# A change to a kernel

A Trainium2 kernel in Tile for eight cores. Each change is traced through the code before it is run; then its result is given, and at the end why.

## The inputs

From the reference program:

~~~python
kernel_name = 'mk_rec_standalone_d1_rec_r8_242de6'
_drawn_inputs = setup_float32
def setup_float32(seed: int=0):
    np.random.seed(seed)
    _w = jnp.asarray
    def _rec_inputs():
        import jax
        import jax.numpy as jnp
        _rk = jax.random.key(0)
        r_x = -0.000718957 + 1.00057 * jax.random.normal(jax.random.fold_in(_rk, 1), (512, 40, 32), jnp.float32)
        return r_x
    r_x = _rec_inputs()
    def _L0_rec_setup():
        import jax, jax.numpy as jnp
        import numpy as np
        B, F0, D = (256, 40, 32)
        LAYER0, LAYER1 = (128, 128)
        key = jax.random.key(0)
        k1, k2, k3 = jax.random.split(key, 3)
        x = jax.random.normal(k1, (B, F0, D), dtype=jnp.float32)
        W0 = jax.random.normal(k2, (F0, F0, LAYER0), dtype=jnp.float32) * 0.05
        b0 = jnp.zeros((LAYER0,), dtype=jnp.float32)
        W1 = jax.random.normal(k3, (F0, LAYER0 // 2, LAYER1), dtype=jnp.float32) * 0.05
        b1 = jnp.zeros((LAYER1,), dtype=jnp.float32)
        return {'x': x, 'W0': W0, 'b0': b0, 'W1': W1, 'b1': b1}
    _L0_rec_all = _L0_rec_setup()
    _L0_rec_in = {k: v for k, v in _L0_rec_all.items() if k in ('W0', 'b0', 'W1', 'b1')}
    del _L0_rec_all
    return {'r_x': r_x, 'L0_rec_W0': _L0_rec_in['W0'], 'L0_rec_b0': _L0_rec_in['b0'], 'L0_rec_W1': _L0_rec_in['W1'], 'L0_rec_b1': _L0_rec_in['b1']}
def setup_float32(seed=0):
    import zlib
    import numpy as np
    out = dict(_drawn_inputs(seed))
    spreads = {'L0_rec_b0': (0.0, 0.312), 'L0_rec_b1': (0.0, 0.1)}
    factors = {}
    for name, (base, spread) in spreads.items():
        noise = np.random.default_rng([zlib.crc32(name.encode()), seed]).standard_normal(out[name].shape)
        drawn = base * np.exp(spread * noise) if base else spread * noise
        out[name] = jnp.asarray(drawn.astype(out[name].dtype))
    for name, factor in factors.items():
        out[name] = (out[name] * factor).astype(out[name].dtype)
    return out
def setup_inputs():
    return {k: jnp.asarray(v).astype(jnp.bfloat16) for k, v in setup_float32(0).items()}
~~~

## The kernel

This version passes the check below.

~~~python
from contextlib import ExitStack
import numpy as np
import ml_dtypes
from concourse import bass, mybir
BF = mybir.dt.bfloat16
F32 = mybir.dt.float32
ACTF = mybir.ActivationFunctionType
ALU = mybir.AluOpType
AX = mybir.AxisListType
F, D, R = 40, 32, 128
NB = 64
CHUNKS = [8, 8, 16, 16, 16]
STARTS = [sum(CHUNKS[:c]) for c in range(len(CHUNKS))]
SPREAD = "PDDDD"
ORDER = """
    S:00 S:01 S:02 q:00 q:02 W:3 S:10 q:10 W:2 S:11 L0:00 q:01 q:11 S:03 L0:01 S:12 q:03 L0:02 q:12 L0:03 S:13 r0:0
    W:1 S:20 q:13 S:21 R0:02 q:20 L0:10 h:01 L0:11 q:21 hc:012 L0:12 L0:13 h:00 r0:1 S:22 hc:002 S:23 q:22 L0:20 R0:12
    p:00 L0:21 q:23 L0:22 p:01 L0:23 p:02 S:30 r0:2 S:31 p:03 S:32 q:30 L1:00 R0:22 L1:01 p:04 q:31 S:33 L0:30 q:33
    L0:31 q:32 p:10 L1:02 p:11 L1:03 p:12 L0:32 p:13 L0:33 L1:04 r0:3 p:14 S:40 r1:0 S:41 R0:32 q:40 S:42 L1:10 R1:02
    p:20 q:41 L1:11 S:43 L0:40 q:42 p:21 L1:12 q:43 L1:13 p:22 L1:14 L0:41 r1:1 p:23 L0:42 L0:43 L1:20 p:24 r0:4
    L1:21 p:30 L1:22 R1:11 p:31 L1:23 p:32 L1:24 p:33 L1:30 r1:2 p:34 L1:31 p:40 L1:32 L1:33 p:41 L1:34 R1:21 p:42
    L1:40 r1:3 R0:41 L1:41 R1:32 p:43 L1:42 p:44 L1:43 L1:44 r1:4
""".split()
NT = 7
SW = (1, 3, 5, 7)
KR = 120
GD = (1, 8, 15)
GN = (7, 7, 6)
def input_shard_spec():
    return {"r_x": (("core_a", "core_b", "hbm"), None, None)}
def _pairs():
    rows = {}
    for g in range(3):
        for t in range(GN[g]):
            for p in range(39):
                rows[t, 40 * g + p] = divmod(41 * p + GD[g] + t, 40)
    for i in range(F):
        rows[6, 80 + i] = (i, i)
    assert len({frozenset(r) for r in rows.values()}) == 820
    return rows
def _consts():
    sel = np.zeros((104, 4, 128), np.float32)
    cd = np.zeros((128, NT, 56), np.float32)
    for (t, p), (i, j) in _pairs().items():
        base = 64 * (t % 2)
        sel[base + i, t // 2, p] = 1.0
        sel[base + j, t // 2, p] = 1.0
        if i == j:
            cd[p, t, 16 + i] = 2.0
        else:
            cd[p, t, 16 + i] = -1.0
            cd[p, t, 16 + j] = -1.0
    for p in range(64, 80):
        cd[p, 6, p - 64] = 1.0
    selh = np.zeros((64, 4, 128), np.float32)
    for p in range(128):
        for J in range(4):
            selh[4 * (p % 16) + J, J, p] = 1.0
    ident = np.eye(128, dtype=np.float32)
    bf = ml_dtypes.bfloat16
    first = np.zeros((128, 128), np.float32)
    first[0] = 1.0
    over_d = np.zeros((128, CHUNKS[-1] // 4, CHUNKS[-1]), np.float32)
    for k in range(CHUNKS[-1] // 4):
        for p in range(128):
            over_d[p, k, 4 * k + p // D] = 1.0
    return (sel.astype(bf).reshape(104, -1),
            np.concatenate([cd.reshape(128, -1), ident], 1).astype(bf),
            selh.astype(bf).reshape(64, -1),
            np.concatenate([first, over_d.reshape(128, -1)], 1).astype(bf))
def _ap(t, offset, dims):
    return bass.AP(tensor=t.tensor, offset=t.offset + offset, ap=[list(d) for d in dims])
def kernel(tc, ins, outs):
    nc = tc.nc
    x, w0, b0, w1, b1 = (ins[k][:] for k in ("r_x", "L0_rec_W0", "L0_rec_b0", "L0_rec_W1", "L0_rec_b1"))
    out = outs[0][:, :].rearrange("(r p) f -> p r f", r=8)
    c_sel, c_rest, c_selh, c_tail = _consts()
    d_sel = nc.inline_tensor(c_sel, name="c_sel")
    d_rest = nc.inline_tensor(c_rest, name="c_rest")
    d_selh = nc.inline_tensor(c_selh, name="c_selh")
    d_tail = nc.inline_tensor(c_tail, name="c_tail")
    NC = len(CHUNKS)
    ncol = [nb * D for nb in CHUNKS]
    colsl = [slice(s * D, (s + nb) * D) for s, nb in zip(STARTS, CHUNKS)]
    bsl = [slice(s, s + nb) for s, nb in zip(STARTS, CHUNKS)]
    rw = lambda r: r * R
    U0, U1 = 6, 19
    with (
        tc.sbuf_pool(name="const", bufs=1) as cp,
        tc.sbuf_pool(name="work", bufs=2) as wp,
        tc.tile_pool(name="scr", bufs=1, space=bass.MemoryType.DRAM) as dp,
        tc.psum_pool(name="ps_a", bufs=3) as pa,
        tc.psum_pool(name="ps_b", bufs=1) as pb,
        ExitStack() as late,
    ):
        xd = [dp.tile([F, n], BF, name=f"xd{c}") for c, n in enumerate(ncol)]
        wd = dp.tile([20 * (U0 + U1), R], BF, name="wd")
        sel = cp.tile([104, 4, 128], BF, name="sel")
        rest = cp.tile([128, NT * 56 + 128], BF, name="rest")
        cd = rest[:, 0:NT * 56].rearrange("p (t m) -> p t m", t=NT)
        ident = rest[:, NT * 56:]
        selh = cp.tile([64, 4, 128], BF, name="selh")
        groups = [[0, 1], [2], list(range(3, NC))]
        gcol = [slice(colsl[g[0]].start, colsl[g[-1]].stop) for g in groups]
        xt = [cp.tile([104, g.stop - g.start], BF, name=f"xt{k}") for k, g in enumerate(gcol)]
        wn = cp.tile([KR, NT, 128], BF, name="wn")
        wt = cp.tile([KR, NT, 128], BF, name="wt")
        v = cp.tile([KR, NT, 128], BF, name="v")
        w1s = [cp.tile([128, 4, 128], BF, name=f"w1s{i}") for i in range(5)]
        bias_b = cp.tile([128, 2], BF, name="bias_b")
        bias = cp.tile([128, 2], F32, name="bias")
        xa = [cp.tile([128, 5, n], BF, name=f"xa{c}") for c, n in enumerate(ncol)]
        ysum0 = cp.tile([128, NB], BF, name="ysum0")
        ysum1 = cp.tile([128, NB], BF, name="ysum1")
        junk = cp.tile([128, 256], BF, name="junk")
        scrap = cp.tile([128, D], BF, name="scrap")
        tiny = cp.tile([128, 2], BF, name="tiny")
        b1row = cp.tile([128, 128], BF, name="b1row")
        tail = cp.tile([128, 128 + CHUNKS[-1] * CHUNKS[-1] // 4], BF, name="tail")
        over_d = tail[:, 128:].rearrange("p (k m) -> p k m", m=CHUNKS[-1])
        def xcols(c):
            g = min(max(c - 1, 0), 2)
            return xt[g], slice(colsl[c].start - gcol[g].start, colsl[c].stop - gcol[g].start)
        late.enter_context(tc.manual_schedule())
        def load_x(e, g, part):
            lo, hi = (STARTS[groups[g][0]], STARTS[groups[g][-1]] + CHUNKS[groups[g][-1]])
            e.dma_start(out=xt[g][part:part + F, :].rearrange("p (b d) -> p b d", d=D),
                        in_=_ap(x, lo * F * D, [[D, F], [F * D, hi - lo], [1, D]]))
        def load_xd(e, c):
            e.dma_start(out=xd[c][:].rearrange("i (b d) -> i b d", d=D),
                        in_=_ap(x, STARTS[c] * F * D, [[D, F], [F * D, CHUNKS[c]], [1, D]]))
        def load_xa(e, c):
            e.dma_start(out=xa[c][:].rearrange("p i n -> p (i n)"),
                        in_=xd[c][:].rearrange("(a i) n -> a (i n)", i=5)[:, None, :].to_broadcast([8, 16, 5 * ncol[c]]))
        def upper(e, g):
            e.dma_start(out=wn[40 * g:40 * g + 39, 0:GN[g], :].rearrange("p t s -> p (t s)"),
                        in_=_ap(w0, rw(GD[g]), [[rw(41), 39], [1, rw(GN[g])]]))
        def lower(e, g):
            n = 40 - GD[g] - GN[g] + 1
            e.dma_start(out=wt[40 * g:40 * g + n, 0:GN[g], :],
                        in_=_ap(w0, rw(40 * GD[g]), [[rw(41), n], [rw(40), GN[g]], [1, R]]))
        def lower_wrapped(e, g):
            n = 40 - GD[g] - GN[g] + 1
            e.dma_start(out=wt[40 * g + n:40 * g + 39, 0:GN[g], :],
                        in_=_ap(wd[:], rw(20 * (n + GD[g] - 40 + U0) + 20 - GD[g]), [[rw(20), 39 - n], [rw(19), GN[g]], [1, R]]))
        def load_w1(e, i):
            e.dma_start(out=w1s[i][:].rearrange("p j s -> p (j s)"),
                        in_=_ap(w1, rw(64 * i), [[rw(320), 8], [rw(4), 16], [1, 4 * R]]))
        sp_, ac, po = nc.sync, nc.scalar, nc.gpsimd
        nc.vector.memset(tiny[:], 0.0)
        nc.vector.memset(wn[:], 0.0)
        nc.vector.memset(xt[0][32:64, :], 0.0)
        nc.vector.memset(junk[:], 0.0)
        nc.vector.memset(wt[:], 0.0)
        nc.vector.memset(xt[1][32:64, :], 0.0)
        nc.vector.memset(xt[2][32:64, :], 0.0)
        nc.vector.memset(b1row[:], 0.0)
        half = rw(10)
        for e, u, lo, hi in ((sp_, U1, 21, U0), (ac, U0, 1620 - 41 * U0, 0)):
            e.dma_start(out=_ap(wd[:], rw(20 * hi), [[2 * half, u], [half, 2], [1, half]]),
                        in_=_ap(w0, rw(lo), [[rw(41), u], [half, 2], [1, half]]))
        nc.scalar.activation(tiny[:, 0:1], tiny[:, 1:2], ACTF.Square)
        load_x(sp_, 0, 0)
        ac.dma_start(out=sel[:].rearrange("p t m -> p (t m)"), in_=d_sel[:, :])
        load_x(sp_, 0, 64)
        upper(po, 0)
        upper(po, 1)
        upper(po, 2)
        po.dma_start(out=wn[80:120, 6, :], in_=_ap(w0, 0, [[rw(41), 40], [1, R]]))
        lower(ac, 1)
        lower(sp_, 0)
        lower(po, 2)
        lower_wrapped(sp_, 0)
        lower_wrapped(ac, 2)
        lower_wrapped(sp_, 1)
        sp_.dma_start(out=rest[:], in_=d_rest[:, :])
        load_xd(po, 0)
        load_x(sp_, 1, 0)
        load_x(sp_, 1, 64)
        with nc.allow_non_contiguous_dma(reason="biases"):
            po.dma_start(out=bias_b[:, 0:1], in_=_ap(b0, 0, [[1, 128], [1, 1]]))
        load_xd(po, 1)
        sp_.dma_start(out=selh[:].rearrange("p j m -> p (j m)"), in_=d_selh[:, :])
        load_xa(sp_, 0)
        load_w1(po, 0)
        load_w1(sp_, 1)
        load_w1(po, 2)
        load_xa(sp_, 1)
        load_w1(po, 3)
        load_w1(po, 4)
        load_x(sp_, 2, 0)
        load_x(sp_, 2, 64)
        for c in range(2, NC):
            load_xd(po, c)
        with nc.allow_non_contiguous_dma(reason="biases"):
            po.dma_start(out=bias_b[:, 1:2], in_=_ap(b1, 0, [[1, 128], [1, 1]]))
        po.dma_start(out=b1row[0:1, :], in_=_ap(b1, 0, [[128, 1], [1, 128]]))
        po.dma_start(out=tail[:], in_=d_tail[:, :])
        z, z1, r0, h0, h1, hr, sps = {}, {}, {}, {}, {}, {}, {}
        def sums(c, k):
            if k == 0:
                z[c] = wp.tile([128, NT, ncol[c]], BF, name="z", bufs=3)
            xs, cs = xcols(c)
            sps[c, k] = pa.tile([128, 2, 512], F32, name="sp", tag="sp")
            for t in range(2 * k, min(2 * k + 2, NT)):
                part = slice(64 * (t % 2), 64 * (t % 2) + F) if t < 6 else slice(0, 104)
                nc.tensor.matmul(sps[c, k][:, t % 2, :ncol[c]], lhsT=sel[part, k, :],
                                 rhs=xs[part, cs], start=True, stop=True)
        def squares(c, k):
            m = min(2, NT - 2 * k)
            nc.scalar.activation(z[c][:, 2 * k:2 * k + m, :], sps[c, k][:, 0:m, :ncol[c]], ACTF.Square)
        def layer0(c, k):
            if k == 0:
                h0[c] = pb.tile([128, 512], F32, name="h0", tag="h0")
            for t in range(2 * k, min(2 * k + 2, NT)):
                nc.tensor.matmul(h0[c][:, :ncol[c]], lhsT=v[:, t, :], rhs=z[c][0:KR, t, :], start=t == 0, stop=t == NT - 1)
        def relu0(c):
            r0[c] = wp.tile([128, ncol[c]], BF, name="r0", bufs=3)
            nc.scalar.activation(r0[c][:], h0[c][:, :ncol[c]], ACTF.Relu, bias=bias[:, 0:1], scale=0.5)
        def spread_mm(c, k):
            n = ncol[c]
            if c not in hr:
                hr[c] = wp.tile([128, 4, n], BF, name="hr", bufs=3)
            ps = pa.tile([128, 2, 512], F32, name="sp", tag="sp")[:, :, :n]
            sps[c, "h", k] = ps
            for q in range(2):
                nc.tensor.matmul(ps[:, q, :], lhsT=selh[:, 2 * k + q, :], rhs=r0[c][0:64, :], start=True, stop=True)
        def spread_cp(c, k, e):
            (e.copy if e is nc.scalar else e.tensor_copy)(hr[c][:, 2 * k:2 * k + 2, :], sps[c, "h", k])
        def spread_dma(c):
            hr[c] = wp.tile([128, 4, ncol[c]], BF, name="hr", bufs=3)
            for a in range(8):
                (nc.gpsimd if a in SW else nc.sync).dma_start(out=hr[c][16 * a:16 * a + 16, :, :], in_=r0[c][0:64, :])
        def reduce_d(dst, src, e):
            with nc.allow_low_precision("sums are accumulated in fp32 and rounded once"):
                if e == 1:
                    for b in range(src.shape[1] // D):
                        nc.scalar.activation(scrap[128 - src.shape[0]:, :], src[:, b * D:(b + 1) * D], ACTF.Copy, accum_out=dst[:, b:b + 1])
                    return
                nc.vector.tensor_reduce(dst, src.rearrange("p (b d) -> p b d", d=D), axis=AX.X, op=ALU.add)
        def red0(c, e):
            reduce_d(ysum0[64:128, bsl[c]], r0[c][64:128, :], e)
        def product(c, i):
            n = ncol[c]
            z1[c, i] = wp.tile([128, 4, n], BF, name="z1", bufs=8)
            nc.vector.tensor_mul(z1[c, i][:], hr[c][:], xa[c][:, i, None, :].to_broadcast([128, 4, n]))
        def layer1(c, i):
            n = ncol[c]
            if i == 0:
                if c == NC - 2:
                    h1[c] = pa.tile([128, 2, 512], F32, name="sp", tag="sp")[:, 0, :]
                else:
                    h1[c] = pb.tile([128, 512], F32, name="h1", tag="h1")[:]
            if c == NC - 1:
                layer1_rows(c, i)
                return
            for J in range(4):
                nc.tensor.matmul(h1[c][:, :n], lhsT=w1s[i][:, J, :], rhs=z1[c, i][:, J, :], start=(i, J) == (0, 0), stop=(i, J) == (4, 3))
        def layer1_rows(c, i):
            for k in range(ncol[c] // 128):
                ps = h1[c][:, 128 * k:128 * (k + 1)]
                if i == 0:
                    nc.tensor.matmul(ps, lhsT=tail[:, 0:128], rhs=b1row[:, :], start=k == 0, stop=False)
                for J in range(4):
                    nc.tensor.matmul(ps, lhsT=z1[c, i][:, J, 128 * k:128 * (k + 1)], rhs=w1s[i][:, J, :], start=False, stop=(i, J, k) == (4, 3, ncol[c] // 128 - 1))
        def relu1(c):
            n = ncol[c]
            r0[c, 1] = wp.tile([128, n], BF, name="r1")
            if c < NC - 1:
                nc.scalar.activation(r0[c, 1][:], h1[c][:, :n], ACTF.Relu, bias=bias[:, 1:2])
            else:
                nc.scalar.activation(r0[c, 1][:, 0:n // 2], h1[c][:, 0:n // 2], ACTF.Relu)
                nc.vector.tensor_scalar_max(r0[c, 1][:, n // 2:n], h1[c][:, n // 2:n], 0.0)
        def red1(c, e):
            reduce_d(ysum1[:, bsl[c]], r0[c, 1][:], e)
        def direct0(yp, lo, hi):
            nc.tensor.matmul(yp[:, 0:64], lhsT=ysum0[64:128, lo:hi], rhs=ident[64:128, 64:128], start=True, stop=True)
        def send(k):
            cc.remote_dma_broadcast_einops(every[k][:], mine[k][:], remote_sem=cc.sems[k], repeat="R p f -> S p R f")
        def send_most():
            n = STARTS[NC - 1]
            yp = pa.tile([128, 2, 512], F32, name="sp", tag="sp")[0:n, 0, 0:192]
            direct0(yp, 0, n)
            nc.tensor.matmul(yp[:, 64:192], lhsT=ysum1[:, 0:n], rhs=ident[:, :], start=True, stop=True)
            nc.scalar.copy(mine[0][:], yp)
            send(0)
        def last_direct():
            yl = pb.tile([128, 512], F32, name="h0", tag="h0")[0:CHUNKS[-1], 0:192]
            direct0(yl, STARTS[NC - 1], NB)
            nc.scalar.copy(mine[1][:, 0:64], yl[:, 0:64])
            return yl
        def send_last(yl):
            c = NC - 1
            nk = ncol[c] // 128
            for k in range(nk):
                nc.tensor.matmul(yl[:, 64:192], lhsT=over_d[:, k, :], rhs=r0[c, 1][:, 128 * k:128 * (k + 1)], start=k == 0, stop=k == nk - 1)
            nc.vector.tensor_copy(mine[1][:, 64:192], yl[:, 64:192])
            send(1)
        def store(lo, hi, k):
            cc.wait_inc(cc.sems[k], 16, acquire=[every[k][:]])
            nc.sync.dma_start(out=out[lo:hi], in_=every[k][:])
        def keep_warm(k):
            assert not h1
            warm = pb.tile([128, 256], F32, name="warm", tag="h1")
            for _ in range(k):
                nc.tensor.matmul(warm[:], lhsT=junk[:, 0:128], rhs=junk[:, 0:256], start=True, stop=True)
        keep_warm(13)
        def pair_weights():
            nc.vector.tensor_add(v[:, 0:4, :], wn[:, 0:4, :], wt[:, 0:4, :])
            nc.vector.tensor_add(v[:, 4:7, :], wn[:, 4:7, :], wt[:, 4:7, :])
            nc.vector.tensor_copy(bias[:, 0:1], bias_b[:, 0:1])
        def square_weights():
            dps = pb.tile([128, 128], F32, name="dps", tag="h1")
            for t in range(NT):
                nc.tensor.matmul(dps[64:120, :], lhsT=cd[0:KR, t, :], rhs=v[:, t, :], start=t == 0, stop=t == NT - 1)
            nc.vector.tensor_copy(v[64:120, 6, :], dps[64:120, :])
        def second_bias():
            nc.vector.tensor_copy(bias[:, 1:2], bias_b[:, 1:2])
        def start_h(c):
            relu0(c)
            if SPREAD[c] == "D":
                spread_dma(c)
            if 0 < c < NC - 1:
                load_xa(nc.sync, c + 1)
        stages = {
            "S": sums, "q": squares, "L0": layer0, "r0": start_h, "h": spread_mm,
            "hc": lambda c, k, e: spread_cp(c, k, (None, nc.scalar, nc.vector)[e]),
            "p": product, "L1": layer1, "r1": relu1, "R0": red0, "R1": red1,
            "W": keep_warm,
        }
        before = {"L0:00": pair_weights, "L0:02": square_weights, "r1:0": second_bias}
        last = STARTS[NC - 1]
        early = {item for item in ORDER if item[0] == "R" and (int(item[3]) < NC - 1)}
        sent = False
        cc = None
        for n_done, item in enumerate(ORDER):
            name, at = item.split(":")
            at = [int(a) for a in at] if name != "W" else [int(at)]
            if item == "p:20":
                every = [cp.tile([n, 8, 192], BF, name=f"every{n}") for n in (last, NB - last)]
                mine = [cp.tile([n, 192], BF, name=f"mine{n}") for n in (last, NB - last)]
                cc = late.enter_context(tc.collective(
                    replica_groups=[list(range(8))], shared_outs=[e[:] for e in every], sems=2))
            if item in before:
                before[item]()
            stages[name](*at)
            if not sent and name == "L1" and early <= set(ORDER[:n_done]):
                send_most()
                sent = True
            if item == f"L1:{NC - 1}3":
                yl = last_direct()
        assert sent
        store(0, last, 0)
        send_last(yl)
        store(last, NB, 1)
~~~

## The check

Each version is built for the chip and then run in the instruction-level simulator with its race detector on. The run must end, and the outputs must be finite and agree with the reference within bounds. A version can fail by a data race, a semaphore race, a deadlock, NaN or inf, wrong values, a read of memory that it has not written, or a refusal by the build. The simulator fills memory that was never written with NaN and refuses most reads of bytes that still belong to an earlier tile. Tile gives a tile its slot at its first write; tiles of one tag take their slots in the order in which the code first writes them, while other ready work may be reordered; a deadlock over slots is found when the kernel is built.

## Change 1, to the kernel above

~~~diff
--- before.py
+++ after.py
@@ -13,13 +13,13 @@
 STARTS = [sum(CHUNKS[:c]) for c in range(len(CHUNKS))]
 SPREAD = "PDDDD"
 ORDER = """
-    S:00 S:01 S:02 q:00 q:02 W:3 S:10 q:10 W:2 S:11 L0:00 q:01 q:11 S:03 L0:01 S:12 q:03 L0:02 q:12 L0:03 S:13 r0:0
-    W:1 S:20 q:13 S:21 R0:02 q:20 L0:10 h:01 L0:11 q:21 hc:012 L0:12 L0:13 h:00 r0:1 S:22 hc:002 S:23 q:22 L0:20 R0:12
-    p:00 L0:21 q:23 L0:22 p:01 L0:23 p:02 S:30 r0:2 S:31 p:03 S:32 q:30 L1:00 R0:22 L1:01 p:04 q:31 S:33 L0:30 q:33
-    L0:31 q:32 p:10 L1:02 p:11 L1:03 p:12 L0:32 p:13 L0:33 L1:04 r0:3 p:14 S:40 r1:0 S:41 R0:32 q:40 S:42 L1:10 R1:02
-    p:20 q:41 L1:11 S:43 L0:40 q:42 p:21 L1:12 q:43 L1:13 p:22 L1:14 L0:41 r1:1 p:23 L0:42 L0:43 L1:20 p:24 r0:4
-    L1:21 p:30 L1:22 R1:11 p:31 L1:23 p:32 L1:24 p:33 L1:30 r1:2 p:34 L1:31 p:40 L1:32 L1:33 p:41 L1:34 R1:21 p:42
-    L1:40 r1:3 R0:41 L1:41 R1:32 p:43 L1:42 p:44 L1:43 L1:44 r1:4
+    S:10 S:11 q:10 S:00 q:11 W:2 S:01 q:01 W:2 S:02 q:02 W:2 S:03 q:00 W:1 S:12 D:0 q:03 q:12 L0:00 L0:01 L0:02
+    L0:03 S:13 S:20 r0:0 S:21 q:13 L0:10 R0:02 q:20 h:00 L0:11 hc:002 q:21 L0:12 L0:13 h:01 S:22 r0:1 hc:012 S:23
+    q:22 L0:20 R0:12 p:00 L0:21 q:23 L0:22 p:01 S:40 p:02 S:41 q:40 S:42 p:03 L0:23 L1:00 p:04 q:42 L1:01 S:43 p:10
+    r0:2 L1:02 p:11 q:41 L1:03 p:12 L1:04 q:43 p:13 S:30 r1:0 S:31 q:30 p:14 S:32 L1:10 R1:02 q:31 R0:22 L1:11 S:33
+    L0:30 q:32 L0:31 p:20 q:33 L1:12 L0:32 p:21 L0:33 L1:13 r0:3 L1:14 p:22 L0:40 r1:1 L0:41 R1:11 p:23 L0:42 L0:43
+    L1:20 p:24 r0:4 L1:21 R0:32 R0:41 L1:22 p:30 L1:23 p:31 L1:24 p:32 L1:30 p:33 r1:2 L1:31 R1:22 p:34 L1:32 L1:33
+    p:40 L1:34 p:41 L1:40 r1:3 p:42 L1:41 R1:32 p:43 L1:42 p:44 L1:43 L1:44 r1:4
 """.split()
 NT = 7
 SW = (1, 3, 5, 7)
@@ -326,9 +326,9 @@
             "S": sums, "q": squares, "L0": layer0, "r0": start_h, "h": spread_mm,
             "hc": lambda c, k, e: spread_cp(c, k, (None, nc.scalar, nc.vector)[e]),
             "p": product, "L1": layer1, "r1": relu1, "R0": red0, "R1": red1,
-            "W": keep_warm,
+            "W": keep_warm, "D": lambda c: square_weights(),
         }
-        before = {"L0:00": pair_weights, "L0:02": square_weights, "r1:0": second_bias}
+        before = {min(("L0:00", "D:0"), key=ORDER.index): pair_weights, "r1:0": second_bias}
         last = STARTS[NC - 1]
         early = {item for item in ORDER if item[0] == "R" and (int(item[3]) < NC - 1)}
         sent = False
~~~

### Trace

1. The diff, hunk by hunk.
 - Hunk 1 replaces the `ORDER` string. It touches the issue order on PE, ACT, DVE and the DMA queues, and the first-write order of tags `sp`, `h0`, `h1`, `z`, `r0`, `hr`, `z1` and `r1`. A new item `D:0` appears, and `R1:21` becomes `R1:22`.
 - Hunk 2 adds `"D": lambda c: square_weights()`, drops the `L0:02` hook, and keys `pair_weights` by `min(("L0:00", "D:0"), key=ORDER.index)`.

2. Is every item still present exactly once?
 - S and q each cover 00-03, 10-13, 20-23, 30-33 and 40-43, with group 4 now before group 3.
 - L0 has all 20 items, and p and L1 have all 25 each. r0 and r1 run 0 to 4.
 - h has 00 and 01, hc has 002 and 012. R0 has 02, 12, 22, 32, 41; R1 has 02, 11, 22, 32.
 - Nothing is missing, so no tile is left unwritten by omission.

3. Does `D:0` parse and run in the right place? `at` becomes `[0]`, and the lambda takes one argument. `D:0` precedes `L0:00`, so `min` gives `D:0` and `pair_weights` is called just before the stage.
 - The DVE order is then: add `v[:, 0:4]`, add `v[:, 4:7]`, copy `bias`.
 - PE then runs seven matmuls `lhsT=cd[0:KR, t, :], rhs=v[:, t, :]`, and DVE copies `dps[64:120]` into `v[64:120, 6, :]`.
 - Formerly L0:00 and L0:01 ran first, but they read only t=0..3, which the copy does not touch. The arithmetic is unchanged. L0:03 (t=6) follows the copy in both versions.

4. Who holds tag `h1` (one bank) around `D:0`? The initial `keep_warm(13)`, then W:2, W:2, W:2 and W:1 each write a `warm` tile, all on PE. `dps` follows, is read by its DVE copy, and `h1[0]` comes at L1:00, much later. `assert not h1` holds, since the last W precedes the first L1. After that come L1:00-04 and r1:0, then L1:10-14 and r1:1, then L1:20-24 and r1:2, then L1:40. Each reader is listed before the next first write, so this bank never waits on a later item.

5. Could `sp` (three slots of two banks, six banks) deadlock? Opening: S:10, S:11, q:10, S:00, q:11, S:01, q:01, S:02, q:02, S:03, q:00.
 - Taken from a free pool, at most three are live.
 - Taken strictly in rotation, S:03 wants the slot of S:00, whose reader q:00 is listed after it. ACT reaches q:00 through q:10, q:11, q:01 and q:02, which need S:10, S:11, S:01 and S:02, all ahead of S:03 on PE. No cycle forms.
 - The middle in rotation: S:12 reuses S:01, S:13 S:02, S:20 S:03, S:21 S:12, h:00 S:13, h:01 S:20, S:22 S:21, S:23 h:00, S:40 h:01. Readers q:01, q:02, q:03, q:12, q:13, q:20, q:21, hc:002 and hc:012 are each listed before the reuse.
 - Then S:41 reuses S:22, S:42 S:23, S:43 S:40, S:30 S:41 (q:41 is earlier), S:31 S:42, S:32 S:43, S:33 S:30.
 - The end: L1:30 takes one until r1:3, and `send_most` another. Room remains.

6. Tag `h0`, one bank: L0:00-03 then r0:0 before L0:10; L0:13 then r0:1 before L0:20; L0:23 then r0:2 before L0:30; L0:33 then r0:3 before L0:40; r0:4 before `last_direct`. The groups never overlap, so no `start` clears another group's written bits. The Trainium skill's PSUM page makes that clearing a whole-bank matter per quadrant, and each open group here has its own bank.

7. Is `z` (three slots) safe with the new sequence 1, 0, 2, 4, 3? First writes are q:10, q:01, q:20, q:40, q:30. q:40 needs one of z[1] or z[0] free: L0:03 and L0:13 are both listed earlier. q:30 needs another: z[0] and z[2] are done by L0:23, also earlier. z[0] first gets its k=1 slice through q:01, but q:00 fills k=0 before L0:00 reads it. L0:01, L0:02 and L0:03 follow q:01, q:02 and q:03. The remaining L0 items likewise each follow their own q; for example L0:32 comes after q:32.

8. The three-slot tags `r0` and `hr`.
 - r0:3 reuses `r0[0]`, whose readers R0:02, h:00 and h:01 are past.
 - r0:4 reuses `r0[1]`, read by R0:12 and the spread DMAs issued at r0:1.
 - `hr[0]` is first written by hc:002, before r0:1's DMAs write `hr[1]`. hc:012 fills its second half before p:00.
 - `hr[3]` at r0:3 needs p:00-04 past: p:04 is. `hr[4]` at r0:4 needs p:10-14 past: p:14 is.
 - Each p of chunks 1-4 follows its r0, for example p:10 after r0:1 and p:20 after r0:2.

9. `z1` has eight slots. Live count: p:00-03 gives 4, L1:00 leaves 3, then it moves between 3 and 5 through p:13 and p:14, and stays near 4 to the end. Every L1 follows its own p: L1:04 after p:04, L1:14 after p:14, L1:34 after p:34, L1:44 after p:44. Eight is not reached.

10. `r1` has two slots. r1:2 needs R1:02 past; r1:3 needs R1:11; r1:4 needs R1:22. All are listed earlier. R1:22 now takes the `nc.vector.tensor_reduce` branch inside `allow_low_precision`, on an SBUF source [128, 512] into `ysum1[:, 16:32]`... chunk 2 starts at 16, so that slice is right. It no longer uses `scrap`; R1:11 and R0:41 still do, both on ACT.

11. Does `send_most` fire with complete sums? `early` holds R0:02, 12, 22, 32 and R1:02, 11, 22, 32. The last is R1:32, and the next L1 item is L1:42. By then all columns 0:48 of `ysum0` and `ysum1` are written. L1:43 triggers `last_direct`, after R0:41 wrote columns 48:64. `sent` is true at the end.

12. Input loads and DMA queues: S:40 reads `xt[2]`, loaded and zeroed before the loop begins. xa[2], xa[3], xa[4] are loaded at r0:1, r0:2, r0:3, before p:20, p:30, p:40. No load waits on a later PE item. The collective still opens at p:20, but now before r0:3; its tiles are first written only in `send_most`, and that opening leaves the r0:3 DMAs on their own buffers. The internals of `tc.collective` are not printed.

13. Weighing: no fault was found. The riskiest new access is S:03 taking its `sp` slot with q:00 still listed after it; q:00's place on ACT, needing only S:00 and earlier PE work, closes it. Second is `square_weights` running before L0:00, closed by `pair_weights` being hooked to `D:0`. The forecast is a pass, with the remaining doubt in the unseen collective and builder.

Verdict before the run: it passes the check (chance of passing: 92 in 100).

### Result

The version passed the check.

## Why change 1 passed

A near version read memory that it had not written, or went out of bounds:

~~~text
concourse.bass_interp.WorkerFailure: Worker process crashed during simulation: 1 (exit code 1), 2 (exit code 1), 3 (exit code 1), 5 (exit code 1), 6 (exit code 1), 7 (exit code 1), 8 (exit code 1)
Worker 1 raised RuntimeError: Attempt to read data for sbuf tensor v_122 (id: 14) accessed memory that's uninitialized
(The other workers' errors are in this exception's `raised`, and on stderr.)
~~~

From that version to this one:

~~~diff
--- before.py
+++ after.py
@@ -329,5 +329,5 @@
             "W": keep_warm, "D": lambda c: square_weights(),
         }
-        before = {"L0:00": pair_weights, "r1:0": second_bias}
+        before = {min(("L0:00", "D:0"), key=ORDER.index): pair_weights, "r1:0": second_bias}
         last = STARTS[NC - 1]
         early = {item for item in ORDER if item[0] == "R" and (int(item[3]) < NC - 1)}
~~~

The weakest place is the new `D:0` item, which runs `square_weights` before any layer-0 matmul. Its matmuls read `rhs=v[:, t, :]` for all seven t. The only earlier writes of `v` are the two `nc.vector.tensor_add` lines in `pair_weights`, which cover `v[:, 0:4, :]` and `v[:, 4:7, :]`.

`before = {min(("L0:00", "D:0"), key=ORDER.index): pair_weights, ...}` picks the earlier item in `ORDER`. That is `D:0`, so the adds are issued first and Tile orders the matmuls after them.

The near version keyed `pair_weights` to `"L0:00"`, which stands after `D:0`. `square_weights` was then issued while nothing had written `v`. The message says so: "Attempt to read data for sbuf tensor v_122 (id: 14) accessed memory that's uninitialized". That one line is the whole difference between the two versions. The rule comes from the code and the message: here a tile is read in the order the code issues, and an ordinary matmul's read of never-written memory is refused.

In the original kernel the `L0:00` hook came before the `L0:02` hook, so the adds preceded `square_weights` there too.

On a chip. No chip run of this version is shown, and a pass in the simulator leaves that open.

The trace in hindsight. The forecast was right. Step 3 decided it: `min` gives `D:0`, so the adds precede `square_weights`; step 13 ranked this second, behind the `sp` slots.

Step 9 is false in "stays near 4 to the end". Ten `L1` items are done against twelve `p` items at `L1:14`, leaving 2, and nineteen against twenty at `L1:33`, leaving 1. Its conclusion that eight is not reached stands.

Step 1 overstates the change. The first-write order changes for `sp`, for `z` and, through `dps` and the `W` items, for `h1`. For `h0`, `r0`, `hr`, `z1` and `r1` the tiles are first written in the same order in both strings, and the DMAs issued from the loop keep their order too.

Step 12 left the collective's internals open; the pass settles that opening it before `r0:3` does no harm in the simulator. The step is false in "its tiles are first written only in `send_most`": `mine[1]`, for one, is first written in `last_direct`, by `nc.scalar.copy(mine[1][:, 0:64], yl[:, 0:64])`. That is later still, so nothing turns on it.

To carry over. When a reordering moves a step that reads a tile ahead of the item a hook is keyed to, find which item now comes first in the order list and check that the tile's writer is hooked before it.
